# Causal attention regrouped into score blocks of 32 queries by 4 heads, with right-aligned probability rows and re-placed scratch buffers

A Trainium2 kernel in raw Bass, reviewed for correctness before it was run.

## The reference

~~~python
import numpy as np
import jax
import jax.numpy as jnp
def _softmax(x, axis=-1):
    return jax.nn.softmax(x, axis=axis)
def _gelu(x):
    return jax.nn.gelu(x, approximate=True)
def _silu(x):
    return jax.nn.silu(x)
def _sigmoid(x):
    return jax.nn.sigmoid(x)
def _layernorm(x, axis=-1, eps=1e-05):
    m = jnp.mean(x, axis=axis, keepdims=True)
    v = jnp.var(x, axis=axis, keepdims=True)
    return (x - m) / jnp.sqrt(v + eps)
def _scatter_add(tgt, idx, src, axis=0):
    return tgt.at[idx].add(src)
def _segment_sum(src, seg, n):
    return jax.ops.segment_sum(src, seg, n)
kernel_name = 'mk_adaln_d1_jaxref_r8_d33931'
def setup_inputs(seed: int=0):
    np.random.seed(seed)
    _w = jnp.asarray
    def _L0_attn_setup():
        import jax, jax.numpy as jnp
        import numpy as np
        B, S, HID = (1, 512, 256)
        NH, NKV, D = (16, 4, 128)
        QPG = NH // NKV
        GROUP = (QPG + 2) * D
        TOTAL = NKV * GROUP
        key = jax.random.key(seed)
        k0, k1, k2 = jax.random.split(key, 3)
        x = jax.random.normal(k0, (B, S, HID), dtype=jnp.float32)
        weight_qkv = jax.random.normal(k1, (TOTAL, HID), dtype=jnp.float32) * 0.02
        weight_proj = jax.random.normal(k2, (HID, NH * D), dtype=jnp.float32) * 0.02
        return {'x': x, 'weight_qkv': weight_qkv, 'weight_proj': weight_proj}
    _L0_attn_in = _L0_attn_setup()
    def _L0_ffn_setup():
        import jax, jax.numpy as jnp
        import numpy as np
        HIDDEN = 256
        INTER = 1024
        SCALE = 64.0
        def fwht(x):
            orig_shape = x.shape
            n = orig_shape[-1]
            x = x.reshape(-1, n)
            h = 1
            while h < n:
                x = x.reshape(-1, n // (2 * h), 2, h)
                a, b = (x[:, :, 0, :], x[:, :, 1, :])
                x = jnp.stack([a + b, a - b], axis=2).reshape(-1, n)
                h *= 2
            return (x / jnp.sqrt(jnp.asarray(n, x.dtype))).reshape(orig_shape)
        key = jax.random.key(seed)
        ks = jax.random.split(key, 8)
        inp = jax.random.normal(ks[0], (4, 256, HIDDEN), dtype=jnp.float32)
        SU_ug = jnp.where(jax.random.bernoulli(ks[1], 0.5, (HIDDEN,)), 1.0, -1.0).astype(jnp.float32)
        SU_dp = jnp.where(jax.random.bernoulli(ks[2], 0.5, (INTER,)), 1.0, -1.0).astype(jnp.float32)
        Wscale_ug = jax.random.uniform(ks[3], (2 * INTER,), jnp.float32, 0.5, 1.5)
        Wscale_dp = jax.random.uniform(ks[4], (HIDDEN,), jnp.float32, 0.5, 1.5)
        W_up = jax.random.normal(ks[5], (INTER, HIDDEN), dtype=jnp.float32) * 0.02
        W_gate = jax.random.normal(ks[6], (INTER, HIDDEN), dtype=jnp.float32) * 0.02
        W_down = jax.random.normal(ks[7], (HIDDEN, INTER), dtype=jnp.float32) * 0.02
        return {'input': inp, 'SU_ug': SU_ug, 'SU_dp': SU_dp, 'Wscale_ug': Wscale_ug, 'Wscale_dp': Wscale_dp, 'W_up': W_up, 'W_gate': W_gate, 'W_down': W_down}
    _L0_ffn_in = _L0_ffn_setup()
    _L0_c = _w((lambda *s: np.random.randn(*s).astype(np.float32) * 0.05)(2, 256))
    _L0_wmod = _w((lambda *s: np.random.randn(*s).astype(np.float32) * 0.05)(256, 6 * 256) * 256 ** (-0.5))
    _d = {'L0_attn_x': _L0_attn_in['x'], 'L0_attn_weight_qkv': _L0_attn_in['weight_qkv'], 'L0_attn_weight_proj': _L0_attn_in['weight_proj'], 'L0_ffn_SU_ug': _L0_ffn_in['SU_ug'], 'L0_ffn_SU_dp': _L0_ffn_in['SU_dp'], 'L0_ffn_Wscale_ug': _L0_ffn_in['Wscale_ug'], 'L0_ffn_Wscale_dp': _L0_ffn_in['Wscale_dp'], 'L0_ffn_W_up': _L0_ffn_in['W_up'], 'L0_ffn_W_gate': _L0_ffn_in['W_gate'], 'L0_ffn_W_down': _L0_ffn_in['W_down'], 'L0_c': _L0_c, 'L0_wmod': _L0_wmod}
    _x0 = _d['L0_attn_x']
    _d['L0_attn_x'] = jax.random.normal(jax.random.fold_in(jax.random.key(seed), 1), (2, 1024, 256), dtype=_x0.dtype)
    del _x0
    return _d
def reference(L0_attn_x, L0_attn_weight_qkv, L0_attn_weight_proj, L0_ffn_SU_ug, L0_ffn_SU_dp, L0_ffn_Wscale_ug, L0_ffn_Wscale_dp, L0_ffn_W_up, L0_ffn_W_gate, L0_ffn_W_down, L0_c, L0_wmod):
    def _L0_attn_ref(x, weight_qkv, weight_proj):
        import jax, jax.numpy as jnp
        import numpy as np
        B, S, HID = (1, 512, 256)
        NH, NKV, D = (16, 4, 128)
        QPG = NH // NKV
        GROUP = (QPG + 2) * D
        TOTAL = NKV * GROUP
        b, s, _ = x.shape
        qkv = jnp.einsum('bsh,ph->bsp', x, weight_qkv).reshape(b, s, NKV, GROUP)
        q = qkv[..., :QPG * D].reshape(b, s, NKV, QPG, D)
        k = qkv[..., QPG * D:(QPG + 1) * D]
        v = qkv[..., (QPG + 1) * D:]
        scale = 1.0 / jnp.sqrt(jnp.float32(D))
        scores = jnp.einsum('bsgqd,btgd->bgqst', q, k) * scale
        causal = jnp.tril(jnp.ones((s, s), dtype=bool))
        scores = jnp.where(causal, scores, jnp.finfo(scores.dtype).min)
        attn = jax.nn.softmax(scores, axis=-1)
        out = jnp.einsum('bgqst,btgd->bsgqd', attn, v)
        out = out.reshape(b, s, NH * D)
        return jnp.einsum('bse,he->bsh', out, weight_proj)
    def _L0_ffn_ref(input, SU_ug, SU_dp, Wscale_ug, Wscale_dp, W_up, W_gate, W_down):
        import jax, jax.numpy as jnp
        import numpy as np
        HIDDEN = 256
        INTER = 1024
        SCALE = 64.0
        def fwht(x):
            orig_shape = x.shape
            n = orig_shape[-1]
            x = x.reshape(-1, n)
            h = 1
            while h < n:
                x = x.reshape(-1, n // (2 * h), 2, h)
                a, b = (x[:, :, 0, :], x[:, :, 1, :])
                x = jnp.stack([a + b, a - b], axis=2).reshape(-1, n)
                h *= 2
            return (x / jnp.sqrt(jnp.asarray(n, x.dtype))).reshape(orig_shape)
        n = SU_ug.shape[0]
        x = input.reshape(-1, n)
        x = fwht(x * SU_ug) / SCALE
        x_up = x @ W_up.T * (Wscale_ug[:INTER] * SCALE)
        x_gate = x @ W_gate.T * (Wscale_ug[INTER:] * SCALE)
        x = jax.nn.silu(x_gate) * x_up
        x = fwht(x * SU_dp) / SCALE
        x = x @ W_down.T * (Wscale_dp * SCALE)
        return x.reshape(input.shape)
    x = L0_attn_x
    mod = (_silu(L0_c) @ L0_wmod).reshape(L0_c.shape[0], 6, 1, -1)
    sa, ca, ga, sb, cb, gb = (mod[:, 0], mod[:, 1], mod[:, 2], mod[:, 3], mod[:, 4], mod[:, 5])
    ga = (2 * (ga >= 0) - 1) * jnp.maximum(jnp.abs(ga), 0.25)
    gb = (2 * (gb >= 0) - 1) * jnp.maximum(jnp.abs(gb), 0.25)
    h = _layernorm(x, axis=-1) * (1 + ca) + sa
    x = x + ga * _L0_attn_ref(h, L0_attn_weight_qkv, L0_attn_weight_proj)
    h = _layernorm(x, axis=-1) * (1 + cb) + sb
    x = x + gb * _L0_ffn_ref(h, L0_ffn_SU_ug, L0_ffn_SU_dp, L0_ffn_Wscale_ug, L0_ffn_Wscale_dp, L0_ffn_W_up, L0_ffn_W_gate, L0_ffn_W_down)
    return x
_drawn_inputs = setup_inputs
def setup_inputs(seed=0):
    import zlib
    import numpy as np
    out = dict(_drawn_inputs(seed))
    spreads = {}
    factors = {}
    for name, (base, spread) in spreads.items():
        noise = np.random.default_rng([zlib.crc32(name.encode()), seed]).standard_normal(out[name].shape)
        drawn = base * np.exp(spread * noise) if base else spread * noise
        out[name] = jnp.asarray(drawn.astype(out[name].dtype))
    for name, factor in factors.items():
        out[name] = (out[name] * factor).astype(out[name].dtype)
    return out
~~~

## The kernel before

This version passed the check below.

Parts that the change does not touch are left out, as marked.

~~~python
import numpy as np
import concourse.bass as bass
from concourse import mybir
from contextlib import ExitStack
F32 = mybir.dt.float32
F32R = mybir.dt.float32r
ALU = mybir.AluOpType
ACT = mybir.ActivationFunctionType
AX = mybir.AxisListType
P = 128
B, SEQ, HID = 2, 1024, 256
NKV, QPG, D = 4, 4, 128
INTER = 1024
KH = HID // P
NT = SEQ // P
NM = INTER // P
CH = 512
CT = CH // P
NC_B = SEQ // CH
LP = 2
NP = NT // LP
GW = (QPG + 2) * D
SCALE = float(D) ** -0.5
EPS = 1e-5
MASKED = -1e30
STEPS = [NT - 1 - s for s in range(NT)]
UNITS = [(i, j) for i in STEPS for j in range(i + 1)]
NU = len(UNITS)
LAST = {i: max(n for n, u in enumerate(UNITS) if u[0] == i) for i in STEPS}
SA, CA, GA, SB, CB, GB = range(6)
SCORES_AT = {7: (0, 2, 4, 9), 6: (0, 1, 3, 6), 5: (0, 2, 3, 6), 4: (0, 1, 3, 4),
             3: (0, 0, 2, 3), 2: (0, 0, 0, 2), 1: (0, 0, 0, 2)}
PROJECT_AT = 1
def walk():
    out = [("C", 0, 0), ("C", 1, 0), ("C", 2, 0), ("C", 3, 0), ("VT", 0, 0), ("C", 4, 0), ("C", 5, 0), ("L", 0, 0)]
    for h in range(QPG):
        out += [("S", STEPS[0], h), ("C", 6 + h, 0)]
    out += [("C", 10, 0), ("S", STEPS[1], 0), ("C", 11, 0)]
    lag = 2
    def values(n):
        out.append(("V", n, 0))
        i, j = UNITS[n]
        if i < STEPS[0] and j == min(PROJECT_AT, i):
            out.append(("Y", i + 1, 0))
    for n, (i, j) in enumerate(UNITS[:-1]):
        out += [("S", i - 1, h) for h in range(QPG) if (n or h) and SCORES_AT[i][h] == 2 * j]
        out.append(("T", n, 0))
        out += [("S", i - 1, h) for h in range(QPG) if (n or h) and SCORES_AT[i][h] == 2 * j + 1]
        if n >= lag:
            values(n - lag)
    out += [("V", NU - 3, 0), ("V", NU - 2, 0), ("T", NU - 1, 0), ("Y", 2, 0), ("V", NU - 1, 0), ("Y", 1, 0), ("Y", 0, 0)]
    return out
WALK = walk()
PIECES = [0, 1, 4, 5, 2, 3]
FIRST = [("P", 0), ("P", 1), ("G", 0), ("P", 2), ("G", 1), ("D", 0), ("P", 3), ("G", 2), ("D", 1), ("P", 4), ("G", 3),
         ("D", 2), ("P", 5), ("G", 4), ("D", 3), ("L", 0), ("G", 5), ("D", 4), ("L", 1), ("G", 6), ("D", 5), ("L", 2),
         ("G", 7), ("L", 3), ("D", 6)]
def halves(i):
    n = (i + 1) * P
    return (2, n // 2) if n > CH else (1, n)
def build(nc, x_in, wqkv, wproj, wmod, c_cols, wug, wdn, su_ug, su_dp, ws_ug, ws_dp, ident_in, mask_in, had_in, out):
    ctx = ExitStack()
    with ctx:
        def sb(name, shape, dt=F32):
            return ctx.enter_context(nc.sbuf_tensor(name, shape, dt))
        def sem(name):
            return ctx.enter_context(nc.semaphore(name))
        x = sb("x", [P, B * NT, HID])
        h_hi = sb("h_hi", [P, KH, B * SEQ], F32R)
        h_lo = sb("h_lo", [P, KH, B * SEQ], F32R)
        q_hi = sb("q_hi", [P, QPG, SEQ], F32R)
# ... lines 72 to 108 left out
        ws_d = sb("ws_d", [P, KH])
        sc = sb("sc", [P, 4, KH, B])
        scb = sb("scb", [P, KH, B, P])
        flat = prob[:, :, :, :].rearrange("p a h n -> p (a h n)")
        def part(start, *shape):
            size = int(np.prod(shape))
            names = "abcd"[:len(shape)]
            return flat[:, start:start + size].rearrange(
                f"p ({' '.join(names)}) -> p {' '.join(names)}", **dict(zip(names, shape)))
        vt = prob[:, 1, 0, :]
        xhat = [xhat0, part(0, LP, HID)]
        h32 = [h320, part(512, KH, LP * P)]
        wmod_sb = part(1024, KH, 6 * HID)
        guard_a, guard_b = part(5248, B, HID), part(5760, B, HID)
        had_f = part(6272, 2, 2 * P)
        raw = [prob[:, n // 2, n % 2 * 2:n % 2 * 2 + 2, CH:2 * CH] for n in range(4)]
        raw += [raw_down[:, n * KH * CH:(n + 1) * KH * CH].rearrange("p (k n) -> p k n", k=KH) for n in range(2)]
        raw_dn = raw_down[:, :].rearrange("p (a k o n) -> p a k o n", a=2, k=KH, o=2)
        g32, silu, yt = (prob[:, n // 2, n % 2 * 2:n % 2 * 2 + 2, 0:CH] for n in range(3))
        o_out = prob[:, 1, 2, :].rearrange("p (t n) -> p t n", t=CT)
        raw_hi = [w_hi[:, :, 0:CH], o_hi[:, :, :]]
        raw_lo = [w_lo[:, :, 0:CH], o_lo[:, :, :]]
        wu_hi = q_hi[:, :, :].rearrange("p (k b) n -> p k (b n)", k=KH)
        wu_lo = q_lo[:, :, :].rearrange("p (k b) n -> p k (b n)", k=KH)
        wd_hi = [a[:, :].rearrange("p (m n) -> p m n", m=4) for a in (k_hi, k_lo)]
        wd_lo = [a[:, :, :].rearrange("p m d -> p (m d)").rearrange("p (m n) -> p m n", m=4) for a in (v_hi, v_lo)]
        g_hi, g_lo = pt_hi, pt_lo
        psum = [ctx.enter_context(nc.psum_tensor(f"ps{n}", [P, 2 * CH], F32)) for n in range(4)]
        S = [psum[0], psum[1]]
        T = [psum[2][:, 0:CH], psum[2][:, CH:2 * CH]]
        X = [psum[3][:, 0:CH], psum[3][:, CH:2 * CH]]
        O = [X[s % 2] for s in range(NT - 1)] + [psum[1][:, CH:2 * CH]]
        x_in_s = [sem(f"x_loaded{c}") for c in range(NC_B)] + [sem("x_loaded_rest")]
        c_s, ident_s, small_s = sem("c_loaded"), sem("ident_loaded"), sem("small_loaded")
        wmod_s = [sem(f"wmod_loaded{n}") for n in range(2)]
        wraw_s = sem("w_raw_loaded")
        wpraw_s = sem("wp_raw_loaded")
        consts = sem("constants_made")
        silu_e = sem("mod_exp")
        silu_c = sem("mod_silu")
        mod_mm = sem("mod_multiplied")
        mod_ok, gate_ok = sem("mod_ready"), sem("gate_ready")
        dve_self = sem("dve_self")
        pool_self = sem("pool_self")
        dve_gate, act_gate, pool_gate = sem("dve_gate"), sem("act_gate"), sem("pool_gate")
        ln = [{k: sem(f"ln{r}_{k}") for k in ("stats", "aggr", "vare", "rstd", "xhat", "tr", "h32", "hi", "lo")} for r in range(3)]
        LN_SLOTS = [2, 1, 1]
# ... lines 156 to 170 left out
        PER_PE = {qkv_done: 12, vtr_done: 2, s_done: 32, t_done: NU, pv_done: NU, y_done: NT}
        PER_ACT = {qkv_hi: 10, vt_done: 2, v_hi_s: 2, exp_done: 32, pth_done: NU, oh_done: NT}
        PER_DVE = {qkv_lo: 10, v_lo_s: 2, max_done: 32, ptl_done: NU, ol_done: NT, add_done: NT}
        PER_POOL = {prob_done: 32, rinv_done: 32}
        per = {s.name: n for d in (PER_PE, PER_ACT, PER_DVE, PER_POOL) for s, n in d.items()}
        TURNS = B * NKV
        def this(s, t, k):
            return (t + 1) * per[s.name] + k
        CHUNKS = [("v", 0, 0), ("v", 0, 1), ("k", 0, 0), ("k", 0, 1)]
        CHUNKS += [("q", h, 1) for h in range(QPG)] + [("q", h, 0) for h in range(QPG)]
        def bank(c):
            return psum[c // 2][:, c % 2 * CH:(c % 2 + 1) * CH] if c < 4 else X[c % 2]
        def score_banks(i, h):
            at = 0 if halves(i)[0] == 2 else h // 2 * CH
            return S[h % 2][:, at:at + halves(i)[0] * CH]
        def ln_step(r, b, g, slot):
            if r == 1:
                return b * NKV + g, b * -NT + g * LP + NT, b * -1 + 1, b
            n = g * LN_SLOTS[r] + slot
            return n, r // 2 * NT + n * LP, r // 2, r // 2
        W = [X if n == 1 else T for n in range(len(PIECES))]
        def ln_bank(r, g, slot):
            return T[g % 2] if r == 2 else T[slot]
        block = ctx.enter_context(nc.Block())
        @block.sync
        def _(sp):
            sp.sem_inc(out_s, 16)
            def load_x(c):
                sp.dma_start(x[:, c * CT:(c + 1) * CT, :],
                             x_in[c * CT:(c + 1) * CT, :, :].rearrange("t p n -> p t n")).then_inc(x_in_s[min(c, NC_B)], 16)
            def load_wmod(n):
                part_n = slice((0, 2, 6)[n] * HID, (0, 2, 6)[n + 1] * HID)
# ... lines 203 to 213 left out
            for b in range(B):
                for g in range(NKV):
                    t = b * NKV + g
                    sp.wait_ge(wp_ready, t + 1)
                    sp.dma_start(wp_raw[:, :, :],
                                 wproj[bass.ds(g, 1), :, :].rearrange("a p (h n) -> p (a h) n", h=QPG)).then_inc(wpraw_s, 16)
                    sp.wait_ge(w_ready, t + 1)
                    sp.dma_start(w_raw[:, :, :],
                                 wqkv[bass.ds(g + 1, 1), :, :].rearrange("a p (k n) -> p (a k) n", k=KH)).then_inc(wraw_s, 16)
            wide = sum(i + 1 for i in STEPS if i >= CT)
            sp.wait_ge(t_done, this(t_done, TURNS - 1, wide))
            for n in range(4):
                sp.dma_start(raw[n], wug[n, :, :].rearrange("p (k n) -> p k n", k=KH)).then_inc(raw_s[n], 16)
            with sp.Fori(0, B * NC_B) as c:
                sp.wait_ge(fin_s, (c + 2) * 2)
                sp.dma_start(out[bass.ds(c * CT, CT), :, :].rearrange("t p n -> p t n"), o_out).then_inc(out_s, 16)
            sp.wait_ge(out_s, 16 * (B * NC_B + 1))
        @block.gpsimd
        def _(pool):
# ... lines 233 to 236 left out
            g_.memset(mone[:, :], -1.0)
            g_.memset(mhalf[:, :], -0.5).then_inc(pool_self, 1)
            def ln_rstd(r, b, g, slot):
                n = ln_step(r, b, g, slot)[0]
                pool.wait_ge(ln[r]["vare"], n + 1)
                g_.tensor_tensor(rstd[:, slot, :], vare[:, slot, :], mhalf[:, :], ALU.pow).then_inc(ln[r]["rstd"], 1)
            def ln_low(r, b, g, slot):
                n, block, _, _ = ln_step(r, b, g, slot)
                pool.wait_ge(ln[r]["hi"], n + LN_SLOTS[r] + 1)
                at = bass.ds(block * P, LP * P)
                g_.tensor_tensor(h_lo[:, :, at], h32[slot][:, :, :], h_hi[:, :, at].bitcast(F32), ALU.subtract).then_inc(ln[r]["lo"], 1)
            def split_w():
                g_.tensor_scalar(w_hi[:, :, :], w_raw[:, :, :], 1.0, 1.0, ALU.mult, ALU.mult).then_inc(pool_self, 1)
            for r, slots in enumerate(LN_SLOTS):
                pool.sem_inc(ln[r]["lo"], slots)
# ... lines 252 to 257 left out
            split_w()
            for g in range(NP // 2):
                for slot in range(2):
                    ln_low(0, 0, g, slot)
            pool.wait_ge(raw_s[4], 16)
            a = raw_dn
            g_.tensor_tensor(sum_dn, a[:, :, :, 0, :], a[:, :, :, 1, :], ALU.add)
            g_.tensor_tensor(dif_dn, a[:, :, :, 0, :], a[:, :, :, 1, :], ALU.subtract).then_inc(fly_s, 1)
            pool.wait_ge(gate_ok, 1)
            for b in range(B):
                for g in range(NKV):
                    t = b * NKV + g
                    ln_rstd(1, b, g, 0)
                    pool.wait_ge(wpraw_s, (t + 1) * 16)
                    g_.tensor_tensor(wp_raw[:, :, :], wp_raw[:, :, :],
                                     ga_row[:, bass.ds(b, 1), :].to_broadcast([P, QPG, HID]), ALU.mult).then_inc(pool_self, 1)
                    pool.wait_ge(y_done, this(y_done, t, 0))
                    pool.wait_ge(pool_self, t * 3 + 3)
                    pool.sem_inc(pool_gate, 1)
                    g_.tensor_scalar(wp_hi[:, :, :], wp_raw[:, :, :], 1.0, 1.0, ALU.mult, ALU.mult).then_inc(pool_self, 1)
                    pool.wait_ge(pool_self, t * 3 + 4)
                    g_.tensor_tensor(wp_lo[:, :, :], wp_raw[:, :, :], wp_hi[:, :, :].bitcast(F32), ALU.subtract).then_inc(wp_ready, 1)
                    ln_low(1, b, g, 0)
                    for s, i in enumerate(STEPS):
                        for h in range(QPG):
                            e = QPG * s + h
                            pool.wait_ge(exp_done, this(exp_done, t, e + 1))
                            g_.tensor_tensor(rinv[:, s % 2, h:h + 1], rsum[:, s % 2, h:h + 1], mone[:, :],
                                             ALU.pow).then_inc(rinv_done, 1)
                            pool.wait_ge(rinv_done, this(rinv_done, t, e + 1))
                            pool.sem_inc(pool_gate, 1)
                            row = prob[:, s % 2, h, 0:(i + 1) * P]
                            g_.tensor_scalar(row, row, rinv[:, s % 2, h:h + 1], 1.0, ALU.mult, ALU.mult).then_inc(prob_done, 1)
                        if s == 1:
                            pool.wait_ge(wraw_s, (t + 2) * 16)
                            pool.wait_ge(qkv_done, this(qkv_done, t, 12))
                            pool.sem_inc(pool_gate, 1)
                            split_w()
                            pool.wait_ge(pool_self, t * 3 + 5)
                            g_.tensor_tensor(w_lo[:, :, :], w_raw[:, :, :], w_hi[:, :, :].bitcast(F32),
                                             ALU.subtract).then_inc(w_ready, 1)
            def raw_high(n):
                if n >= 2:
                    pool.wait_ge(fmm_s, (n - 1) * KH)
                g_.tensor_scalar(raw_hi[n % 2], raw[PIECES[n]], 1.0, 1.0, ALU.mult, ALU.mult).then_inc(rhi_s, 1)
            pool.wait_ge(raw_s[0], 16)
            raw_high(0)
            pool.wait_ge(rhi_s, 1)
            g_.tensor_tensor(raw_lo[0], raw[0], raw_hi[0].bitcast(F32), ALU.subtract).then_inc(rlo0_s, 1)
            pool.wait_ge(fly_s, 1)
            for one, z in enumerate((sum_dn, dif_dn)):
# ... lines 309 to 322 left out
        def _(act):
# ... lines 324 to 327 left out
            for r, slots in enumerate(LN_SLOTS):
                act.sem_inc(ln[r]["h32"], slots)
                act.sem_inc(ln[r]["hi"], slots)
            act.dma_start(ident[:, :], ident_in).then_inc(ident_s, 16)
            act.wait_ge(c_s, 16)
            a_.activation(sc[:, 1, :, :], sc[:, 0, :, :], ACT.Exp, scale=-1.0).then_inc(silu_e, 1)
            act.dma_start(mask_f[:, :], mask_in).then_inc(small_s, 16)
            act.dma_start(su_u[:, :], su_ug).then_inc(small_s, 16)
# ... lines 336 to 338 left out
            def ln_modulate(r, b, g, slot):
# ... lines 340 to 342 left out
                act.wait_ge(ln[r]["lo"], n + 1)
                act.wait_ge(ln[r]["tr"], n + LN_SLOTS[r] + 1)
                if r == 1:
                    act.sem_inc(act_gate, 1)
                for k in range(KH):
                    for to in (h32[slot][:, k, :], h_hi[:, k, at])[:2 if r == 1 else 1]:
                        last = a_.activation(to, ln_bank(r, g, slot)[:, k * LP * P:(k + 1) * LP * P], ACT.Identity,
                                             scale=cols[:, bass.ds(gain, 1), k, bass.ds(batch, 1)].rearrange("p a b -> p (a b)"),
                                             bias=cols[:, bass.ds(shift, 1), k, bass.ds(batch, 1)].rearrange("p a b -> p (a b)"))
                last.then_inc(ln[r]["hi" if r == 1 else "h32"], 1)
            act.wait_ge(mod_ok, 1)
            for g in range(NP // 2):
# ... lines 355 to 357 left out
            for b in range(B):
                for g in range(NKV):
                    t = b * NKV + g
                    def v_high():
                        for n in range(2):
                            act.wait_ge(vtr_done, this(vtr_done, t, n + 1))
                            a_.activation(v_hi[:, 4 * n:4 * n + 4, :].rearrange("p j d -> p (j d)"), T[n],
                                          ACT.Copy).then_inc(v_hi_s, 1)
                    def chunk(c):
                        what, h, half = CHUNKS[c]
                        act.wait_ge(qkv_done, this(qkv_done, t, c + 1))
                        span = slice(half * CH, (half + 1) * CH)
                        if what == "v":
                            a_.activation(vt[:, span], bank(c), ACT.Copy).then_inc(vt_done, 1)
                        elif what == "k":
                            a_.activation(k_hi[:, span], bank(c), ACT.Copy).then_inc(qkv_hi, 1)
                        else:
                            a_.activation(q_hi[:, h, span], bank(c), ACT.Copy, scale=SCALE).then_inc(qkv_hi, 1)
                    waiting = []
                    def exps():
                        while waiting:
                            i, h = waiting.pop(0)
                            s = NT - 1 - i
                            nb, w = halves(i)
                            act.wait_ge(max_done, this(max_done, t, QPG * s + h + 1))
                            a_.activation(prob[:, s % 2, h, 0:nb * w].rearrange("p (a n) -> p a n", a=nb),
                                          score_banks(i, h).rearrange("p (a n) -> p a n", a=nb)[:, :, 0:w],
                                          ACT.Exp, bias=nmax[:, s % 2, h:h + 1], scale=-1.0,
                                          accum_out=rsum[:, s % 2, h:h + 1]).then_inc(exp_done, 1)
                    for what, n, h in WALK:
                        if what == "C":
                            chunk(n)
                            if n == 3:
                                v_high()
                            exps()
                        if what == "L":
                            ln_modulate(1, b, g, 0)
                        if what == "S":
                            exps()
                            waiting.append((n, h))
                        if what == "T":
                            act.wait_ge(t_done, this(t_done, t, n + 1))
                            a_.activation(pt_hi[:, n % 3, :], T[n % 2], ACT.Copy).then_inc(pth_done, 1)
                            exps()
                        if what == "V" and n == LAST[UNITS[n][0]]:
                            s = NT - 1 - UNITS[n][0]
                            act.wait_ge(pv_done, this(pv_done, t, n + 1))
                            a_.activation(o_hi[:, s % 2, :], O[s], ACT.Copy).then_inc(oh_done, 1)
            a_.activation(sc[:, 1, :, :], sc[:, 0, :, :], ACT.Silu)
            act.wait_ge(raw_s[1], 16)
            act.wait_ge(y_done, (TURNS + 1) * NT)
            a_.activation(raw_hi[1], raw[1], ACT.Copy).then_inc(rhi1_s, 1)
            def weights_high(n):
                piece = PIECES[n]
                for k in range(KH):
                    act.wait_ge(fmm_s, n * KH + k + 1)
                    if piece < 4:
                        a_.activation(wu_hi[:, k, piece * CH:(piece + 1) * CH], W[n][k], ACT.Identity,
                                      scale=su_u[:, k:k + 1]).then_inc(fhi_s, 1)
                    else:
                        for one in range(2):
# ... lines 419 to 422 left out
            def gate(c, m):
                act.wait_ge(g32_s, c * NM + m + 1)
                act.wait_ge(gu_s, c * NM + m + 1)
                a_.activation(silu[:, m % 2, :], S[m % 2][:, 0:CH], ACT.Silu,
                              scale=ws_u[:, NM + m:NM + m + 1]).then_inc(silu_s, 1)
            def down_out(c):
                act.wait_ge(ytr_s, c * KH + KH)
                for k in range(KH):
                    act.wait_ge(dn_s, c * KH + k + 1)
                    act.sem_inc(act_gate, 1)
                    a_.activation(yt[:, k, :], X[k], ACT.Identity,
                                  scale=cols[:, GB, k, bass.ds(c // NC_B, 1)]).then_inc(yt_s, 1)
            for what, n in FIRST:
                if what == "P":
# ... lines 437 to 448 left out
        def _(dve):
# ... lines 450 to 463 left out
            v_.tensor_copy(scb[:, :, :, :], sc[:, 1, :, :].unsqueeze(3).to_broadcast([P, KH, B, P])).then_inc(silu_c, 1)
            def guard(dst, tmp1, tmp2):
                link(v_.scalar_tensor_tensor(tmp1, dst, -1.0, dst, ALU.mult, ALU.max))
                link(v_.tensor_scalar(tmp1, tmp1, 0.25, None, ALU.max))
                link(v_.tensor_scalar(tmp2, dst, 0.0, 2.0, ALU.is_ge, ALU.mult))
                return v_.scalar_tensor_tensor(dst, tmp2, -1.0, tmp1, ALU.add, ALU.mult)
            def ln_front(r, b, g, slot):
# ... lines 471 to 480 left out
                dve.wait_ge(s["aggr"], n + 1)
                v_.tensor_scalar(vare[:, slot, :], mv[:, slot, :, 1], EPS, None, ALU.add).then_inc(s["vare"], 1)
            def ln_normalise(r, b, g, slot):
                s = ln[r]
                n, block, _, _ = ln_step(r, b, g, slot)
                dve.wait_ge(s["tr"], n + 1)
                dve.wait_ge(s["rstd"], n + 1)
                for j in range(LP):
# ... lines 489 to 504 left out
            link(v_.tensor_copy(cols[:, 0:2, :, :], S[0][:, 0:2 * KH * B].rearrange("p (v k b) -> p v k b", v=2, k=KH)))
            v_.tensor_scalar(cols[:, CA, :, :], cols[:, CA, :, :], 1.0, None, ALU.add).then_inc(mod_ok, 1)
            for slot in range(2):
                ln_high(0, 0, 0, slot)
            for slot in range(2):
                ln_normalise(0, 0, 1, slot)
            dve.wait_ge(pool_self, 2)
            v_.tensor_tensor(w_lo[:, :, :], w_raw[:, :, :], w_hi[:, :, :].bitcast(F32), ALU.subtract).then_inc(w_ready, 1)
            for slot in range(2):
                ln_high(0, 0, 1, slot)
# ... lines 515 to 518 left out
            for n in range(2):
                last = v_.tensor_copy(had_r[n], had_f[:, n, :])
            last.then_inc(consts, 1)
            dve.wait_ge(small_s, 5 * 16)
            v_.tensor_scalar(cols[:, CB, :, :], cols[:, CB, :, :], 1.0, None, ALU.add).then_inc(mod_ok, 1)
            guard(ga_row[:, :, :], guard_a, guard_b).then_inc(gate_ok, 1)
            link(guard(cols[:, GB, :, :], sc[:, 2, :, :], sc[:, 3, :, :]))
# ... lines 526 to 528 left out
            for b in range(B):
                for g in range(NKV):
                    t = b * NKV + g
                    def chunk(c):
                        what, h, half = CHUNKS[c]
                        if what == "v":
                            return
                        span = slice(half * CH, (half + 1) * CH)
                        dve.wait_ge(qkv_hi, this(qkv_hi, t, c - 1))
                        if what == "k":
                            v_.tensor_tensor(k_lo[:, span], bank(c), k_hi[:, span].bitcast(F32), ALU.subtract).then_inc(qkv_lo, 1)
                        else:
                            v_.scalar_tensor_tensor(q_lo[:, h, span], bank(c), SCALE, q_hi[:, h, span].bitcast(F32),
                                                    ALU.mult, ALU.subtract).then_inc(qkv_lo, 1)
                    def v_low():
                        for n in range(2):
                            dve.wait_ge(v_hi_s, this(v_hi_s, t, n + 1))
                            v_.tensor_tensor(v_lo[:, 4 * n:4 * n + 4, :].rearrange("p j d -> p (j d)"), T[n],
                                             v_hi[:, 4 * n:4 * n + 4, :].rearrange("p j d -> p (j d)").bitcast(F32),
                                             ALU.subtract).then_inc(v_lo_s, 1)
                    for what, n, h in WALK:
                        if what == "C":
                            chunk(n)
                            if n == 3:
                                v_low()
                            if n == 0:
                                dve.wait_ge(add_done, this(add_done, t, 0))
                                ln_front(1, b, g, 0)
                            if n == 3:
                                ln_normalise(1, b, g, 0)
                        if what == "S":
                            s = NT - 1 - n
                            nb, w = halves(n)
                            dve.wait_ge(s_done, this(s_done, t, QPG * s + h + 1))
                            row = score_banks(n, h).rearrange("p (a n) -> p a n", a=nb)[:, :, 0:w]
                            late = mask_f[:, SEQ - nb * w:SEQ].rearrange("p (a n) -> p a n", a=nb)
                            v_.tensor_tensor_reduce(row, row, late, -1.0, 3.0e38, ALU.add, ALU.min,
                                                    nmax[:, s % 2, h:h + 1]).then_inc(max_done, 1)
                        if what == "T":
                            dve.wait_ge(pth_done, this(pth_done, t, n + 1))
                            v_.tensor_tensor(pt_lo[:, n % 3, :], T[n % 2], pt_hi[:, n % 3, :].bitcast(F32),
                                             ALU.subtract).then_inc(ptl_done, 1)
                        if what == "V" and n == LAST[UNITS[n][0]]:
                            s = NT - 1 - UNITS[n][0]
                            dve.wait_ge(oh_done, this(oh_done, t, s + 1))
                            v_.tensor_tensor(o_lo[:, s % 2, :], O[s], o_hi[:, s % 2, :].bitcast(F32),
                                             ALU.subtract).then_inc(ol_done, 1)
                        if what == "Y":
                            s = NT - 1 - n
                            dve.wait_ge(y_done, this(y_done, t, s + 1))
                            row = x[:, bass.ds(b * NT + n, 1), :].rearrange("p a n -> p (a n)")
                            v_.tensor_tensor(row, O[s][:, 0:HID], row, ALU.add).then_inc(add_done, 1)
            def raw_low(n):
                if n == 1:
                    dve.wait_ge(rhi1_s, 1)
                else:
                    dve.wait_ge(rhi_s, n)
                v_.tensor_tensor(raw_lo[n % 2], raw[PIECES[n]], raw_hi[n % 2].bitcast(F32), ALU.subtract).then_inc(rlo_s, 1)
            def weights_low(n):
                piece = PIECES[n]
                for k in range(KH):
                    dve.wait_ge(fhi_s, n * KH + k + 1)
                    if piece < 4:
                        at = slice(piece * CH, (piece + 1) * CH)
                        v_.scalar_tensor_tensor(wu_lo[:, k, at], W[n][k], su_u[:, k:k + 1], wu_hi[:, k, at].bitcast(F32),
                                                ALU.mult, ALU.subtract).then_inc(wf_ok, 1)
                    else:
                        for one in range(2):
# ... lines 597 to 602 left out
            def gated(c, m):
                dve.wait_ge(silu_s, c * NM + m + 1)
                v_.scalar_tensor_tensor(g32[:, m % 2, :], S[m % 2][:, CH:2 * CH], ws_u[:, m:m + 1], silu[:, m % 2, :],
                                        ALU.mult, ALU.mult).then_inc(g32_s, 1)
                dve.wait_ge(g32_s, c * NM + m + 3)
                v_.tensor_copy(g_hi[:, m % 2, :], g32[:, m % 2, :]).then_inc(ghi_s, 1)
                dve.wait_ge(ghi_s, c * NM + m + 1)
                v_.tensor_tensor(g_lo[:, m % 2, :], g32[:, m % 2, :], g_hi[:, m % 2, :].bitcast(F32),
                                 ALU.subtract).then_inc(g_ok, 1)
            def finish(c):
                dve.wait_ge(out_s, (c + 1) * 16)
                for a in range(2):
                    dve.wait_ge(ytr_s, (c + 1) * KH + a + 1)
                    v_.tensor_tensor(o_out[:, 2 * a:2 * a + 2, :], T[a].rearrange("p (j n) -> p j n", j=2),
                                     x[:, bass.ds(c * CT + 2 * a, 2), :], ALU.add).then_inc(fin_s, 1)
            for what, n in FIRST:
                if what == "P":
# ... lines 620 to 642 left out
        def _(pe):
# ... lines 644 to 646 left out
            pe.sem_inc(ytr_s, KH)
            def three(dst, w_h, w_l, r_h, r_l, start, stop):
                mm(dst, w_h, r_h, start=start, stop=False)
                mm(dst, w_h, r_l, start=False, stop=False)
                return mm(dst, w_l, r_h, start=False, stop=stop)
            for r, slots in enumerate(LN_SLOTS):
                pe.sem_inc(ln[r]["tr"], slots)
            def modulation(dst, v):
                for k in range(KH):
                    for a in range(KH):
# ... lines 657 to 659 left out
            def ln_transpose(r, b, g, slot):
# ... lines 661 to 666 left out
                for k in range(KH):
                    for j in range(LP):
                        last = tr(ln_bank(r, g, slot)[:, (k * LP + j) * P:(k * LP + j + 1) * P],
                                  xhat[slot][:, j, k * P:(k + 1) * P], ident[:, :])
                last.then_inc(ln[r]["tr"], 1)
            pe.wait_ge(silu_c, 1)
            pe.wait_ge(wmod_s[0], 16)
# ... lines 674 to 690 left out
            for b in range(B):
                for g in range(NKV):
                    t = b * NKV + g
                    def chunk(c):
# ... lines 695 to 701 left out
                        elif c == 4:
                            pe.wait_ge(consts, 1)
                        elif c >= 6:
                            pe.wait_ge(qkv_lo, this(qkv_lo, t, c - 3))
                        at = {"q": h, "k": QPG, "v": QPG + 1}[what] * D
                        span = bass.ds(b * SEQ + half * CH, CH)
# ... lines 708 to 718 left out
                    for what, n, h in WALK:
                        if what == "C":
                            chunk(n)
                        if what == "VT":
                            v_transpose()
                        if what == "L":
                            pe.wait_ge(v_lo_s, this(v_lo_s, t, 1))
                            ln_transpose(1, b, g, 0)
                        if what == "S":
                            s = NT - 1 - n
                            e = QPG * s + h
                            if e < QPG:
                                pe.wait_ge(qkv_lo, this(qkv_lo, t, 3 + e))
                            if e >= 2:
                                pe.wait_ge(exp_done, this(exp_done, t, e - 1 if n >= CT or n == CT - 1 and h < 2 else e - 3))
                            nb, w = halves(n)
                            wide = max(w, 2 * P)
                            q_at = slice(n * P, (n + 1) * P)
                            dst = score_banks(n, h)
                            for a in range(nb):
                                mm(dst[:, a * CH:a * CH + wide], q_hi[:, h, q_at], k_hi[:, a * w:a * w + wide],
                                   start=True, stop=False)
                            for a in range(nb):
                                mm(dst[:, a * CH:a * CH + wide], q_hi[:, h, q_at], k_lo[:, a * w:a * w + wide],
                                   start=False, stop=False)
                            for a in range(nb):
                                last = mm(dst[:, a * CH:a * CH + wide], q_lo[:, h, q_at], k_hi[:, a * w:a * w + wide],
                                          start=False, stop=True)
                            last.then_inc(s_done, 1)
                        if what == "T":
                            i, j = UNITS[n]
                            s = NT - 1 - i
                            if n >= 2:
                                pe.wait_ge(ptl_done, this(ptl_done, t, n - 1))
                            elif n == 1:
                                pe.wait_ge(v_lo_s, this(v_lo_s, t, 2))
                            else:
                                pe.wait_ge(ln[1]["hi"], t + 2)
                            for h in range(QPG):
                                if j == 0:
                                    pe.wait_ge(prob_done, this(prob_done, t, QPG * s + h + 1))
                                last = tr(T[n % 2][:, h * P:(h + 1) * P], prob[:, s % 2, h, j * P:(j + 1) * P], ident[:, :])
                            last.then_inc(t_done, 1)
                        if what == "V":
                            i, j = UNITS[n]
                            s = NT - 1 - i
                            if j == 0 and s == 0:
                                pe.wait_ge(qkv_lo, this(qkv_lo, t, 9))
                            elif j == 0 and s == 1:
                                pe.wait_ge(qkv_lo, this(qkv_lo, t, 10))
                            elif j == 0 and s < NT - 1:
                                pe.wait_ge(add_done, this(add_done, t, s - 1))
# ... lines 771 to 857 left out
def kernel(**inputs):
# ... lines 859 to 872 left out
    while len(had) < P:
        had = np.block([[had, had], [had, -had]])
    had = np.concatenate([s * had / n ** 0.5 for n in (HID, INTER) for s in (1, -1)], axis=1).astype(np.float32)
    arrays = {
        "x": x, "wqkv": w, "wproj": wp, "wmod": get("L0_wmod"),
        "c": get("L0_c").reshape(B, KH, P).transpose(2, 1, 0), "wug": wug, "wdn": wdn,
        "su_ug": get("L0_ffn_SU_ug").reshape(KH, P).T, "su_dp": get("L0_ffn_SU_dp").reshape(NM, P).T,
        "ws_ug": get("L0_ffn_Wscale_ug").reshape(2 * NM, P).T, "ws_dp": get("L0_ffn_Wscale_dp").reshape(KH, P).T,
        "ident": np.eye(P, dtype=np.float32),
        "mask": np.concatenate([np.zeros((P, SEQ - P)), np.where(n[None, :] > n[:, None], MASKED, 0.0)], axis=1).astype(np.float32),
        "had": had,
    }
    nc = bacc.Bacc("TRN2", target_bir_lowering=False, num_devices=1, dynamic_dma_scratch_size=1024)
    feed, args = {}, []
    for name, a in arrays.items():
        a = np.ascontiguousarray(a)
        feed[f"in_{name}"] = a
        args.append(nc.dram_tensor(f"in_{name}", a.shape, mybir.dt.from_np(a.dtype), kind="ExternalInput").ap())
    args.append(nc.dram_tensor("out_y", (B * NT, P, HID), F32, kind="ExternalOutput").ap())
# ... lines 892 to 895 left out
~~~

## The change

The change packs 32 queries of all four heads of a group into one 128-row score block. Each block then stops at its own 32-column causal edge instead of the full 128-column one, which trims work from the score matmuls, the max reduction, the exponential and the normalisation. Probability rows are right-aligned, so the columns past each edge sit at fixed places and are zeroed once. The transposes scatter their output back into head-major order, so the value product stays as it was. V gets its own staging buffer, and the feed-forward scratch swaps halves with the raw weights.

~~~diff
--- before.py
+++ after.py
@@ -19,8 +19,10 @@
 NC_B = SEQ // CH
 LP = 2
 NP = NT // LP
 GW = (QPG + 2) * D
+QB = 32
+NQ = P // QB
 SCALE = float(D) ** -0.5
 EPS = 1e-5
 MASKED = -1e30
 STEPS = [NT - 1 - s for s in range(NT)]
@@ -32,11 +34,12 @@
              3: (0, 0, 2, 3), 2: (0, 0, 0, 2), 1: (0, 0, 0, 2)}
 PROJECT_AT = 1
 def walk():
     out = [("C", 0, 0), ("C", 1, 0), ("C", 2, 0), ("C", 3, 0), ("VT", 0, 0), ("C", 4, 0), ("C", 5, 0), ("L", 0, 0)]
-    for h in range(QPG):
-        out += [("S", STEPS[0], h), ("C", 6 + h, 0)]
-    out += [("C", 10, 0), ("S", STEPS[1], 0), ("C", 11, 0)]
+    out += [("C", c, 0) for c in (6, 7, 8)]
+    for a in range(NQ):
+        out += [("S", STEPS[0], a)] + [("C", 9 + a, 0)] * (a < 3)
+    out.append(("S", STEPS[1], 0))
     lag = 2
     def values(n):
         out.append(("V", n, 0))
         i, j = UNITS[n]
@@ -54,11 +57,13 @@
 PIECES = [0, 1, 4, 5, 2, 3]
 FIRST = [("P", 0), ("P", 1), ("G", 0), ("P", 2), ("G", 1), ("D", 0), ("P", 3), ("G", 2), ("D", 1), ("P", 4), ("G", 3),
          ("D", 2), ("P", 5), ("G", 4), ("D", 3), ("L", 0), ("G", 5), ("D", 4), ("L", 1), ("G", 6), ("D", 5), ("L", 2),
          ("G", 7), ("L", 3), ("D", 6)]
-def halves(i):
-    n = (i + 1) * P
+def halves(i, a):
+    n = i * P + (a + 1) * QB
     return (2, n // 2) if n > CH else (1, n)
+def first(i):
+    return SEQ - (i + 1) * P
 def build(nc, x_in, wqkv, wproj, wmod, c_cols, wug, wdn, su_ug, su_dp, ws_ug, ws_dp, ident_in, mask_in, had_in, out):
     ctx = ExitStack()
     with ctx:
         def sb(name, shape, dt=F32):
@@ -114,18 +119,19 @@
             size = int(np.prod(shape))
             names = "abcd"[:len(shape)]
             return flat[:, start:start + size].rearrange(
                 f"p ({' '.join(names)}) -> p {' '.join(names)}", **dict(zip(names, shape)))
-        vt = prob[:, 1, 0, :]
+        vt_buf = sb("vt", [P, SEQ])
+        vt = vt_buf[:, :]
         xhat = [xhat0, part(0, LP, HID)]
         h32 = [h320, part(512, KH, LP * P)]
         wmod_sb = part(1024, KH, 6 * HID)
         guard_a, guard_b = part(5248, B, HID), part(5760, B, HID)
         had_f = part(6272, 2, 2 * P)
-        raw = [prob[:, n // 2, n % 2 * 2:n % 2 * 2 + 2, CH:2 * CH] for n in range(4)]
+        raw = [prob[:, n // 2, n % 2 * 2:n % 2 * 2 + 2, 0:CH] for n in range(4)]
         raw += [raw_down[:, n * KH * CH:(n + 1) * KH * CH].rearrange("p (k n) -> p k n", k=KH) for n in range(2)]
         raw_dn = raw_down[:, :].rearrange("p (a k o n) -> p a k o n", a=2, k=KH, o=2)
-        g32, silu, yt = (prob[:, n // 2, n % 2 * 2:n % 2 * 2 + 2, 0:CH] for n in range(3))
+        g32, silu, yt = (prob[:, n // 2, n % 2 * 2:n % 2 * 2 + 2, CH:2 * CH] for n in range(3))
         o_out = prob[:, 1, 2, :].rearrange("p (t n) -> p t n", t=CT)
         raw_hi = [w_hi[:, :, 0:CH], o_hi[:, :, :]]
         raw_lo = [w_lo[:, :, 0:CH], o_lo[:, :, :]]
         wu_hi = q_hi[:, :, :].rearrange("p (k b) n -> p k (b n)", k=KH)
@@ -142,9 +148,9 @@
         c_s, ident_s, small_s = sem("c_loaded"), sem("ident_loaded"), sem("small_loaded")
         wmod_s = [sem(f"wmod_loaded{n}") for n in range(2)]
         wraw_s = sem("w_raw_loaded")
         wpraw_s = sem("wp_raw_loaded")
-        consts = sem("constants_made")
+        consts, zeros_made = sem("constants_made"), sem("zeros_made")
         silu_e = sem("mod_exp")
         silu_c = sem("mod_silu")
         mod_mm = sem("mod_multiplied")
         mod_ok, gate_ok = sem("mod_ready"), sem("gate_ready")
@@ -179,11 +185,18 @@
         CHUNKS = [("v", 0, 0), ("v", 0, 1), ("k", 0, 0), ("k", 0, 1)]
         CHUNKS += [("q", h, 1) for h in range(QPG)] + [("q", h, 0) for h in range(QPG)]
         def bank(c):
             return psum[c // 2][:, c % 2 * CH:(c % 2 + 1) * CH] if c < 4 else X[c % 2]
-        def score_banks(i, h):
-            at = 0 if halves(i)[0] == 2 else h // 2 * CH
-            return S[h % 2][:, at:at + halves(i)[0] * CH]
+        def score_banks(i, a):
+            nb = halves(i, a)[0]
+            at = 0 if nb == 2 else a // 2 * CH
+            return S[a % 2][:, at:at + nb * CH]
+        q_rows_hi, q_rows_lo = (q[:, :, :].rearrange("p x n -> p (x n)").rearrange(
+            "p (i a h q) -> p i a h q", i=NT, a=NQ, h=QPG) for q in (q_hi, q_lo))
+        def q_part(q_rows, h, half):
+            return q_rows[:, half * CT:(half + 1) * CT, :, h, :].rearrange("p i a q -> p (i a) q")
+        def q_block(q_rows, i, a):
+            return q_rows[:, i, a, :, :].rearrange("p h q -> p (h q)")
         def ln_step(r, b, g, slot):
             if r == 1:
                 return b * NKV + g, b * -NT + g * LP + NT, b * -1 + 1, b
             n = g * LN_SLOTS[r] + slot
@@ -263,8 +276,11 @@
             a = raw_dn
             g_.tensor_tensor(sum_dn, a[:, :, :, 0, :], a[:, :, :, 1, :], ALU.add)
             g_.tensor_tensor(dif_dn, a[:, :, :, 0, :], a[:, :, :, 1, :], ALU.subtract).then_inc(fly_s, 1)
             pool.wait_ge(gate_ok, 1)
+            for quad in range(NQ - 1):
+                last = g_.memset(prob[:, :, quad, SEQ - P + (quad + 1) * QB:SEQ], 0.0)
+            last.then_inc(zeros_made, 1)
             for b in range(B):
                 for g in range(NKV):
                     t = b * NKV + g
                     ln_rstd(1, b, g, 0)
@@ -285,9 +301,9 @@
                             g_.tensor_tensor(rinv[:, s % 2, h:h + 1], rsum[:, s % 2, h:h + 1], mone[:, :],
                                              ALU.pow).then_inc(rinv_done, 1)
                             pool.wait_ge(rinv_done, this(rinv_done, t, e + 1))
                             pool.sem_inc(pool_gate, 1)
-                            row = prob[:, s % 2, h, 0:(i + 1) * P]
+                            row = prob[:, s % 2, h, first(i):first(i) + i * P + (h + 1) * QB]
                             g_.tensor_scalar(row, row, rinv[:, s % 2, h:h + 1], 1.0, ALU.mult, ALU.mult).then_inc(prob_done, 1)
                         if s == 1:
                             pool.wait_ge(wraw_s, (t + 2) * 16)
                             pool.wait_ge(qkv_done, this(qkv_done, t, 12))
@@ -371,17 +387,18 @@
                             a_.activation(vt[:, span], bank(c), ACT.Copy).then_inc(vt_done, 1)
                         elif what == "k":
                             a_.activation(k_hi[:, span], bank(c), ACT.Copy).then_inc(qkv_hi, 1)
                         else:
-                            a_.activation(q_hi[:, h, span], bank(c), ACT.Copy, scale=SCALE).then_inc(qkv_hi, 1)
+                            a_.activation(q_part(q_rows_hi, h, half), bank(c).rearrange("p (r q) -> p r q", q=QB),
+                                          ACT.Copy, scale=SCALE).then_inc(qkv_hi, 1)
                     waiting = []
                     def exps():
                         while waiting:
                             i, h = waiting.pop(0)
                             s = NT - 1 - i
-                            nb, w = halves(i)
+                            nb, w = halves(i, h)
                             act.wait_ge(max_done, this(max_done, t, QPG * s + h + 1))
-                            a_.activation(prob[:, s % 2, h, 0:nb * w].rearrange("p (a n) -> p a n", a=nb),
+                            a_.activation(prob[:, s % 2, h, first(i):first(i) + nb * w].rearrange("p (a n) -> p a n", a=nb),
                                           score_banks(i, h).rearrange("p (a n) -> p a n", a=nb)[:, :, 0:w],
                                           ACT.Exp, bias=nmax[:, s % 2, h:h + 1], scale=-1.0,
                                           accum_out=rsum[:, s % 2, h:h + 1]).then_inc(exp_done, 1)
                     for what, n, h in WALK:
@@ -537,10 +554,10 @@
                         dve.wait_ge(qkv_hi, this(qkv_hi, t, c - 1))
                         if what == "k":
                             v_.tensor_tensor(k_lo[:, span], bank(c), k_hi[:, span].bitcast(F32), ALU.subtract).then_inc(qkv_lo, 1)
                         else:
-                            v_.scalar_tensor_tensor(q_lo[:, h, span], bank(c), SCALE, q_hi[:, h, span].bitcast(F32),
-                                                    ALU.mult, ALU.subtract).then_inc(qkv_lo, 1)
+                            v_.scalar_tensor_tensor(q_part(q_rows_lo, h, half), bank(c).rearrange("p (r q) -> p r q", q=QB), SCALE,
+                                                    q_part(q_rows_hi, h, half).bitcast(F32), ALU.mult, ALU.subtract).then_inc(qkv_lo, 1)
                     def v_low():
                         for n in range(2):
                             dve.wait_ge(v_hi_s, this(v_hi_s, t, n + 1))
                             v_.tensor_tensor(v_lo[:, 4 * n:4 * n + 4, :].rearrange("p j d -> p (j d)"), T[n],
@@ -557,9 +574,9 @@
                             if n == 3:
                                 ln_normalise(1, b, g, 0)
                         if what == "S":
                             s = NT - 1 - n
-                            nb, w = halves(n)
+                            nb, w = halves(n, h)
                             dve.wait_ge(s_done, this(s_done, t, QPG * s + h + 1))
                             row = score_banks(n, h).rearrange("p (a n) -> p a n", a=nb)[:, :, 0:w]
                             late = mask_f[:, SEQ - nb * w:SEQ].rearrange("p (a n) -> p a n", a=nb)
                             v_.tensor_tensor_reduce(row, row, late, -1.0, 3.0e38, ALU.add, ALU.min,
@@ -726,24 +743,23 @@
                             ln_transpose(1, b, g, 0)
                         if what == "S":
                             s = NT - 1 - n
                             e = QPG * s + h
-                            if e < QPG:
-                                pe.wait_ge(qkv_lo, this(qkv_lo, t, 3 + e))
+                            if e == 0:
+                                pe.wait_ge(qkv_lo, this(qkv_lo, t, 6))
                             if e >= 2:
                                 pe.wait_ge(exp_done, this(exp_done, t, e - 1 if n >= CT or n == CT - 1 and h < 2 else e - 3))
-                            nb, w = halves(n)
+                            nb, w = halves(n, h)
                             wide = max(w, 2 * P)
-                            q_at = slice(n * P, (n + 1) * P)
                             dst = score_banks(n, h)
                             for a in range(nb):
-                                mm(dst[:, a * CH:a * CH + wide], q_hi[:, h, q_at], k_hi[:, a * w:a * w + wide],
+                                mm(dst[:, a * CH:a * CH + wide], q_block(q_rows_hi, n, h), k_hi[:, a * w:a * w + wide],
                                    start=True, stop=False)
                             for a in range(nb):
-                                mm(dst[:, a * CH:a * CH + wide], q_hi[:, h, q_at], k_lo[:, a * w:a * w + wide],
+                                mm(dst[:, a * CH:a * CH + wide], q_block(q_rows_hi, n, h), k_lo[:, a * w:a * w + wide],
                                    start=False, stop=False)
                             for a in range(nb):
-                                last = mm(dst[:, a * CH:a * CH + wide], q_lo[:, h, q_at], k_hi[:, a * w:a * w + wide],
+                                last = mm(dst[:, a * CH:a * CH + wide], q_block(q_rows_lo, n, h), k_hi[:, a * w:a * w + wide],
                                           start=False, stop=True)
                             last.then_inc(s_done, 1)
                         if what == "T":
                             i, j = UNITS[n]
@@ -753,12 +769,14 @@
                             elif n == 1:
                                 pe.wait_ge(v_lo_s, this(v_lo_s, t, 2))
                             else:
                                 pe.wait_ge(ln[1]["hi"], t + 2)
+                                pe.wait_ge(zeros_made, 1)
                             for h in range(QPG):
                                 if j == 0:
                                     pe.wait_ge(prob_done, this(prob_done, t, QPG * s + h + 1))
-                                last = tr(T[n % 2][:, h * P:(h + 1) * P], prob[:, s % 2, h, j * P:(j + 1) * P], ident[:, :])
+                                last = tr(T[n % 2].rearrange("p (h a q) -> p a h q", h=QPG, a=NQ)[:, h, :, :],
+                                          prob[:, s % 2, h, first(i) + j * P:first(i) + (j + 1) * P], ident[:, :])
                             last.then_inc(t_done, 1)
                         if what == "V":
                             i, j = UNITS[n]
                             s = NT - 1 - i
@@ -878,9 +896,9 @@
         "c": get("L0_c").reshape(B, KH, P).transpose(2, 1, 0), "wug": wug, "wdn": wdn,
         "su_ug": get("L0_ffn_SU_ug").reshape(KH, P).T, "su_dp": get("L0_ffn_SU_dp").reshape(NM, P).T,
         "ws_ug": get("L0_ffn_Wscale_ug").reshape(2 * NM, P).T, "ws_dp": get("L0_ffn_Wscale_dp").reshape(KH, P).T,
         "ident": np.eye(P, dtype=np.float32),
-        "mask": np.concatenate([np.zeros((P, SEQ - P)), np.where(n[None, :] > n[:, None], MASKED, 0.0)], axis=1).astype(np.float32),
+        "mask": np.concatenate([np.zeros((P, SEQ - QB)), np.where(n[None, :QB] > n[:, None] % QB, MASKED, 0.0)], axis=1).astype(np.float32),
         "had": had,
     }
     nc = bacc.Bacc("TRN2", target_bir_lowering=False, num_devices=1, dynamic_dma_scratch_size=1024)
     feed, args = {}, []
~~~

## The check

The check is the build for the chip, then a run in the instruction-level simulator with its race detector on. The run must end, and the outputs must be finite and agree with the reference within bounds. The ways it can end:

A. it passes
B. a data race: two accesses to the same memory (SBUF, PSUM or DRAM) that nothing orders, a PSUM bank conflict among them
C. a semaphore race: a wait that different increments can meet, or an increment or clear that is not ordered with a wait and can change what the wait sees
D. deadlock or hang: instructions wait on each other for ever, whether the build finds the cycle, the simulator stops, or the run times out
E. NaN or inf turns up in an output or on the way
F. wrong values: finite, but they differ from the reference by more than the check allows
G. a read of memory that was never written or still holds another tile's data, or an access out of bounds
H. the build refuses the kernel: no space, an operand or instruction that the hardware rules do not allow, or a check of the builder such as low-precision accumulation
I. the chip stops the program with an error

## The review, before the run

**Query layout.** `q_rows` views the 4096 columns as (i 8, a 4, h 4, q 32). `q_part` has strides 512 and 128 for i and a, and 4·128 = 512, so `(i a)` merges to [P,16,32] and matches `bank(c)` split by 32. `q_block` is 128 contiguous columns, with row h·32+q. ACT and DVE use the same view.

**Score shapes.** `halves(i, a)` gives 544 or more columns for i ≥ 4 and at most 512 for i = 3. The bank count therefore still depends on i alone, and the `e - 1` / `e - 3` exp waits keep their meaning. Two-bank widths run from 272 to 512. For i = 0, a = 0, `wide` is 256 and reads written K columns. The last 32 columns of `mask_f` compare the key with `n % QB`, which is right for rows h·32+q.

**Query readiness.** All four heads are needed at once. Chunks 4 to 7 bring `qkv_lo` to 6, and `e == 0` waits for 6. Half 0 (chunks 8 to 11) is first read at i = 3, long after V at s = 1 waited for 10. Chunks 8 to 11 write q blocks i = 0..3 while the scores read i = 7 and 6, so they are disjoint.

**Deadlock in the new walk.** The order is C8, S70, C9, S71, C10, S72, C11, S73, S60. ACT does exp S70 at C9, S71 at C10, S72 at C11 and S73 on entering S60. PE needs exp 1 at S72, exp 2 at S73 and exp 3 at S60; each is already behind it in ACT's order. T(0) needs four `prob_done`, hence exp S73, which ACT issues before its T(0) wait. Exp S60 follows T(0), and S(6,2) needs it only later. No cycle.

**Zero padding.** Rows for quad a end at `first(i) + i*P + (a+1)*QB` = 896 + 32(a+1) for every i. The exp and the Pool scaling never enter the cleared tail, and `vt` has left `prob`, so the zeros last all eight turns. PE waits `zeros_made` before T(0).

**Memset against earlier aliases.** Flat 928–1024 lies in `h32[1]`; its DVE and ACT users precede Pool's `hi` waits, and the last Pool read is ordered by Pool's own program order. 1984–2048 and 3040–3072 lie in `wmod_sb`; the modulation results feed DVE work ahead of `gate_ok`. 6080–6144 lies in `guard_b`, last read by the instruction that raises `gate_ok`. `had_f` (6272–6784) is untouched. Exp may run beside the memset, but on other bytes.

**Step reuse of `prob`.** T of step s precedes S of step s+2 in PE order, so the old write-after-read chain holds.

**Feed-forward aliases.** After 26 transposes only i ≤ 3 remains, and `first(3)` is 512. The raw DMA into `0:CH` is therefore disjoint from live rows. `g32`, `silu` and `yt` take the other half, in the same order as before. `o_out` still overlaps `raw[3]`, which is consumed before `finish`.

**Transpose output.** `(h a q) -> p a h q` at quad h writes column head·128 + quad·32 + q, the old `pt_hi` order. The data are 4-byte, so the pairing of narrow transpose outputs described in the Trainium skill's "PSUM — Partial Sum Buffer" page does not apply. A [P,4,32] output against a 128-column moving operand is new here; it depends on the builder comparing sizes rather than exact shapes.

**Space.** `vt_buf` adds 4 KiB per partition. The visible buffers plus estimates for the omitted ones come to roughly 200–212 KiB, against 224 KiB with the DMA scratch cut to 1024. It should fit, but the omitted allocations leave some doubt.

**V staging.** ACT rewrites `vt` only after `qkv_done` of the next turn, which follows the V transposes in PE order.

**Numerics.** Every row keeps at least one unmasked key, and the sum covers exactly the scaled columns.

Least trusted: the strided transpose destination and the extra 4 KiB, both build matters; next, the memset over borrowed scratch.

A 0.77, B 0.06, C 0.01, D 0.02, E 0.01, F 0.03, G 0.01, H 0.08, I 0.01

Forecast: A

## The result

The version failed with a data race.

~~~text
RaceCondition: Single-core race (core 0)
WRITE(prob) without proper synchronization with prior op READ(prob) which is Pool instruction #16, but this WRITE is only synchronized with Pool instructions through #14.
Prior Instruction I-148 :  PL TensorTensor wait:S[ln0_hi]>=6 out=[dt.float32r@h_lo_set+768:[[4096, 128], [2048, 2], [1, 256]]] in=[dt.float32@prob_set+512:[[8192, 128], [1, 512]], dt.float32@h_hi_set+768:[[4096, 128], [2048, 2], [1, 256]]] op=AluOpType.subtract  update:S[ln0_lo]++1
Current Instruction I-153 :  PL Memset wait:S[gate_ready]>=1 out=[dt.float32@prob_set+928:[[8192, 128], [4096, 2], [1, 96]]] mode=Const constant=0 
~~~

## The repair

A later version passed the same check. Against the failing version:

~~~diff
--- before.py
+++ after.py
@@ -271,18 +271,19 @@
             split_w()
             for g in range(NP // 2):
                 for slot in range(2):
                     ln_low(0, 0, g, slot)
             pool.wait_ge(raw_s[4], 16)
             a = raw_dn
             g_.tensor_tensor(sum_dn, a[:, :, :, 0, :], a[:, :, :, 1, :], ALU.add)
             g_.tensor_tensor(dif_dn, a[:, :, :, 0, :], a[:, :, :, 1, :], ALU.subtract).then_inc(fly_s, 1)
             pool.wait_ge(gate_ok, 1)
+            pool.wait_ge(ln[0]["lo"], NP + LN_SLOTS[0])
             for quad in range(NQ - 1):
                 last = g_.memset(prob[:, :, quad, SEQ - P + (quad + 1) * QB:SEQ], 0.0)
             last.then_inc(zeros_made, 1)
             for b in range(B):
                 for g in range(NKV):
                     t = b * NKV + g
                     ln_rstd(1, b, g, 0)
                     pool.wait_ge(wpraw_s, (t + 1) * 16)
                     g_.tensor_tensor(wp_raw[:, :, :], wp_raw[:, :, :],
~~~

## Why

**The two accesses.** `h32 = [h320, part(512, KH, LP * P)]` places `h32[1]` in `prob`, at flat columns 512 to 1024. The new loop `g_.memset(prob[:, :, quad, SEQ - P + (quad + 1) * QB:SEQ], 0.0)` starts at quad 0 with columns 928 to 1024 of both slots. That is the tool's `prob_set+928:[[8192, 128], [4096, 2], [1, 96]]`. The slot 0 part lies inside `h32[1]`.

**The prior read.** Pool runs `ln_low(0, 0, g, slot)` for g = 0, 1 and slot = 0, 1, so n = 0 to 3. It waits for `n + LN_SLOTS[r] + 1`, and the message shows `S[ln0_hi]>=6`, so n = 3: the last call, slot 1. Its output offset agrees: block 6 times 128 is 768. It reads all of `h32[1]` and raises `ln[0]["lo"]`.

**Why nothing orders them.** Between this read and the memset, Pool waits for `raw_s[4]` (a DMA) and `gate_ok` (DVE), and issues the two butterfly instructions, an add and a subtract. Neither wait depends on the completion of the last `ln_low`. The checker does not take Pool's program order as proof that the earlier instruction has finished reading, so a semaphore must carry it.

The phrase "through #14" fits the code. In `ln_modulate`, `act.wait_ge(ln[r]["lo"], n + 1)` needs 4 at n = 3. Two units come from `pool.sem_inc(ln[r]["lo"], slots)`, so only the `ln_low` calls n = 0 and n = 1 are covered. If that knowledge reaches DVE through `h32` and returns by `gate_ok`, then #14, #15 and #16 are n = 1, 2 and 3. Call n = 1 reads the same buffer but is covered, and n = 2 reads `h320`, outside `prob`. Some lines of the chain are left out, so this path is inferred.

**Why the earlier version passed.** It had no Pool write to `prob` straight after these reads. Pool's normalisation of `prob` came only after `exp_done`, much further down the chain.

**The repair.** It adds one line, `pool.wait_ge(ln[0]["lo"], NP + LN_SLOTS[0])`. The value is 4 + 2 = 6: the two initial units plus one from each of the four `ln_low` calls. Six is reached only when all four have completed, including the one named in the message. The wait stands ahead of all three memsets, so it covers each of them.

This is a real completion edge, since the increment hangs on the reading instruction itself. It is not a change that hides the access. No other line changed, and the version passed.

That pass also shows that the rest of the change needed no repair for this check: the 32-query blocks, the strided transpose output, `vt_buf`, the swapped scratch halves and the other memset overlaps with `wmod_sb` and `guard_b`.

**Not settled.** The first stop hides anything after it, but the repaired run closes that for this check. Whether another placement would also do, such as clearing regions not borrowed by `h32[1]`, was not run.

## On a chip

Probably only the checker objects here: the Trainium skill's "GPSIMD Engine Reference" says a Q7 core begins its share of the next Pool instruction once it finishes its share of the last, and both accesses run over all 128 partitions, so each core should overwrite only what it has already read. That page warns of reads of another core's partitions and does not treat this write-after-read case, so this is an inference and was not run on a chip. If the order did break, part of `h_lo` would be computed from zeros.

## The review in hindsight

The review found the exact overlap: "Flat 928–1024 lies in `h32[1]`". It then closed the suspicion with "the last Pool read is ordered by Pool's own program order". That took issue order on one engine as completion order, without checking how the kernel treats it.

The printed code points the other way. Pool waits on its own semaphores before reusing its own results: `pool.wait_ge(rinv_done, this(rinv_done, t, e + 1))` after the `pow`, `pool.wait_ge(pool_self, t * 3 + 4)` before `wp_lo`, and `pool.wait_ge(rhi_s, 1)` before `raw_lo[0]`. Those are reads after writes, but they show that program order alone is not relied on there.

Asking which wait before the memset implies `ln[0]["lo"]` at 6 would have given none. The final list put the memset over borrowed scratch behind two build matters and gave B only 0.06. The query layout, query readiness, zero padding and feed-forward alias checks agree with the repaired run.

## What to carry to other kernels

When a change adds a write into scratch memory borrowed by an earlier phase, list every earlier reader and writer of those bytes, including those on the same engine. For each, name a semaphore increment that cannot come before its completion and a wait, direct or through other engines, for a count that cannot be reached before that increment, or, for compute on the same engine, an explicit drain in between. Program order on one queue did not satisfy the race detector, even with other instructions and unrelated waits in between. Count how far an indirect chain reaches: here it appears to have stopped two instructions short of the last read.
